# Six retained row groups instead of four in the two-pass adjacency product, with the first panel's tile-turning schedule shifted

A Trainium2 kernel in raw Bass, reviewed for correctness before it was run.

## The reference

~~~python
import numpy as np
import jax
import jax.numpy as jnp
def _softmax(x, axis=-1):
    return jax.nn.softmax(x, axis=axis)
def _gelu(x):
    return jax.nn.gelu(x, approximate=True)
def _silu(x):
    return jax.nn.silu(x)
def _sigmoid(x):
    return jax.nn.sigmoid(x)
def _layernorm(x, axis=-1, eps=1e-05):
    m = jnp.mean(x, axis=axis, keepdims=True)
    v = jnp.var(x, axis=axis, keepdims=True)
    return (x - m) / jnp.sqrt(v + eps)
def _scatter_add(tgt, idx, src, axis=0):
    return tgt.at[idx].add(src)
def _segment_sum(src, seg, n):
    return jax.ops.segment_sum(src, seg, n)
kernel_name = 'mk_adj_preln_d1_adj_r2_b00a43'
def setup_inputs(seed: int=0):
    np.random.seed(seed)
    _w = jnp.asarray
    def _rec_inputs():
        import jax
        import jax.numpy as jnp
        _gk = jax.random.key(seed)
        x = 0.0001732 + 1 * jax.random.normal(jax.random.fold_in(_gk, 1), (5120, 64), jnp.float32)
        _a = jax.random.bernoulli(jax.random.fold_in(_gk, 2), 0.00078125, (5120, 5120))
        _af = _a.astype(jnp.float32)
        _af = _af * jax.random.uniform(jax.random.fold_in(_gk, 3), (5120, 5120), jnp.float32, 0.05, 0.02)
        adj = _af
        return (x, adj)
    x, adj = _rec_inputs()
    def _L0_gnn_setup():
        import jax, jax.numpy as jnp
        import numpy as np
        N_USERS = 2048
        N_ITEMS = 3072
        EMB = 64
        LN_EPS = 1e-05
        key = jax.random.key(seed)
        ks = jax.random.split(key, 10)
        N = N_USERS + N_ITEMS
        ego = jax.random.normal(ks[0], (N, EMB), jnp.float32)
        adj = (jax.random.uniform(ks[1], (N, N), jnp.float32) < 0.01).astype(jnp.float32) * 0.02
        xav = float(np.sqrt(6.0 / (EMB + EMB)))
        W_u = jax.random.uniform(ks[2], (EMB, EMB), jnp.float32, -xav, xav)
        W_i = jax.random.uniform(ks[3], (EMB, EMB), jnp.float32, -xav, xav)
        diag_u = jax.random.uniform(ks[4], (N_USERS,), jnp.float32, 0.99, 1.01)
        diag_i = jax.random.uniform(ks[5], (N_ITEMS,), jnp.float32, 0.99, 1.01)
        par_u = jax.random.uniform(ks[6], (2,), jnp.float32, 0.0, 0.99)
        par_i = jax.random.uniform(ks[7], (2,), jnp.float32, 0.0, 0.99)
        ln_gamma = jnp.ones((EMB,), jnp.float32)
        ln_beta = jnp.zeros((EMB,), jnp.float32)
        return {'ego_embeddings': ego, 'adj': adj, 'W_u': W_u, 'diag_u': diag_u, 'par_u': par_u, 'W_i': W_i, 'diag_i': diag_i, 'par_i': par_i, 'ln_gamma': ln_gamma, 'ln_beta': ln_beta}
    _L0_gnn_all = _L0_gnn_setup()
    _L0_gnn_in = {k: v for k, v in _L0_gnn_all.items() if k in ('W_u', 'diag_u', 'par_u', 'W_i', 'diag_i', 'par_i', 'ln_gamma', 'ln_beta')}
    del _L0_gnn_all
    return {'x': x, 'adj': adj, 'L0_gnn_W_u': _L0_gnn_in['W_u'], 'L0_gnn_diag_u': _L0_gnn_in['diag_u'], 'L0_gnn_par_u': _L0_gnn_in['par_u'], 'L0_gnn_W_i': _L0_gnn_in['W_i'], 'L0_gnn_diag_i': _L0_gnn_in['diag_i'], 'L0_gnn_par_i': _L0_gnn_in['par_i'], 'L0_gnn_ln_gamma': _L0_gnn_in['ln_gamma'], 'L0_gnn_ln_beta': _L0_gnn_in['ln_beta']}
def reference(x, adj, L0_gnn_W_u, L0_gnn_diag_u, L0_gnn_par_u, L0_gnn_W_i, L0_gnn_diag_i, L0_gnn_par_i, L0_gnn_ln_gamma, L0_gnn_ln_beta):
    import jax
    import jax.numpy as jnp
    def _L0_gnn_ref(ego_embeddings, adj, W_u, diag_u, par_u, W_i, diag_i, par_i, ln_gamma, ln_beta):
        import jax, jax.numpy as jnp
        import numpy as np
        N_USERS = 2048
        N_ITEMS = 3072
        EMB = 64
        LN_EPS = 1e-05
        nu = diag_u.shape[0]
        res = ego_embeddings
        ego_u = ego_embeddings[:nu]
        ego_i = ego_embeddings[nu:]
        u = par_u[0] * par_u[1] * (diag_u[:, None] * ego_u @ W_u) + ego_u
        i = par_i[0] * par_i[1] * (diag_i[:, None] * ego_i @ W_i) + ego_i
        e = jnp.concatenate([u, i], axis=0)
        h = adj @ (adj.T @ e)
        mu = jnp.mean(h, axis=-1, keepdims=True)
        var = jnp.var(h, axis=-1, keepdims=True)
        out = (h - mu) * jax.lax.rsqrt(var + LN_EPS) * ln_gamma + ln_beta + res
        return out
    h = jnp.maximum(_layernorm(x, axis=-1), 0.0)
    x = x + _L0_gnn_ref(h, adj, L0_gnn_W_u, L0_gnn_diag_u, L0_gnn_par_u, L0_gnn_W_i, L0_gnn_diag_i, L0_gnn_par_i, L0_gnn_ln_gamma, L0_gnn_ln_beta)
    return x
_drawn_inputs = setup_inputs
def setup_inputs(seed=0):
    import zlib
    import numpy as np
    out = dict(_drawn_inputs(seed))
    spreads = {'L0_gnn_ln_gamma': (1.0, 0.2), 'L0_gnn_ln_beta': (0.0, 0.1)}
    factors = {'L0_gnn_diag_u': 8.0, 'L0_gnn_W_i': 2.767, 'L0_gnn_diag_i': 8.0}
    for name, (base, spread) in spreads.items():
        noise = np.random.default_rng([zlib.crc32(name.encode()), seed]).standard_normal(out[name].shape)
        drawn = base * np.exp(spread * noise) if base else spread * noise
        out[name] = jnp.asarray(drawn.astype(out[name].dtype))
    for name, factor in factors.items():
        out[name] = (out[name] * factor).astype(out[name].dtype)
    return out
~~~

## The kernel before

This version passed the check below.

~~~python
import concourse.bass as bass
from concourse import mybir
from contextlib import ExitStack
def gnn_layer_kernel(nc, x, adj, W_u, diag_u, par_u, W_i, diag_i, par_i, gamma, beta, out):
    fp32 = mybir.dt.float32
    ALU = mybir.AluOpType
    ACT = mybir.ActivationFunctionType
    AX = mybir.AxisListType
    P = 128
    Q = 32
    NQ = P // Q
    N, D = x.shape
    BANK = 512
    ROWS = BANK
    GROUPS = N // ROWS
    PAIRS = GROUPS // 2
    RB = ROWS // P
    WIDTH = 2 * BANK
    PANELS = N // WIDTH
    BLOCKS = WIDTH // P
    SEG = WIDTH // NQ
    RETAINED = 4
    RPAIRS = RETAINED // 2
    SPAIRS = PAIRS - RPAIRS
    RING = 6
    HELD_BACK = RETAINED - 1
    HELD_TILES = BLOCKS // 2
    EARLY = 4
    FIRST_LAG = 4
    USER_GROUPS = diag_u.shape[0] // ROWS
    USER_PAIRS = USER_GROUPS // 2
    USER_BLOCKS = USER_GROUPS * RB
    ALL_BLOCKS = GROUPS * RB
    UB = 2 * RB
    EPS = 1e-5
    ctx = ExitStack()
    with ctx:
        def sb(name, shape, dt=fp32):
            return ctx.enter_context(nc.sbuf_tensor(name, shape, dt))
        def pb(name, shape, dt=fp32):
            return ctx.enter_context(nc.psum_tensor(name, shape, dt))
        def sem(name):
            return ctx.enter_context(nc.semaphore(name))
        panel = sb("panel", [P, GROUPS, RB * WIDTH])
        x_sb = sb("x_sb", [P, ALL_BLOCKS, D])
        e_sb = sb("e_sb", [P, ALL_BLOCKS, D])
        at_ring = sb("at_ring", [P, RING, 2, ROWS])
        tT_sb = sb("tT_sb", [D, WIDTH])
        t_blocks = sb("t_blocks", [P, BLOCKS, D])
        t_strided = sb("t_strided", [P, BLOCKS, D])
        ident = sb("ident", [P, P])
        w_blk = sb("w_blk", [P, 2, P])
        c_blk = sb("c_blk", [P, P])
        cg_blk = sb("cg_blk", [P, P])
        diag_sb = sb("diag_sb", [P, ALL_BLOCKS])
        par_sb = sb("par_sb", [P, 2, 2])
        par_product = sb("par_product", [P, 2, 1])
        gamma_sb = sb("gamma_sb", [P, D])
        beta_sb = sb("beta_sb", [P, D])
        eps_sb = sb("eps_sb", [P, 1])
        root_warm = sb("root_warm", [P, 1])
        stats = sb("stats", [P, 2 * PAIRS, 5, UB])
        h_ps = [pb(f"h_ps{k}", [P, BANK]) for k in range(PAIRS)]
        tT_ps = pb("tT_ps", [P, BANK])
        tr_ps = [pb(f"tr_ps{k}", [P, BANK]) for k in range(2)]
        x_in = [sem(f"x_in{u}") for u in range(PAIRS)]
        diag_in = sem("diag_in")
        affine_in = sem("affine_in")
        w_in = sem("w_in")
        w_zeroed = sem("w_zeroed")
        eps_ready = sem("eps_ready")
        ident_ready = sem("ident_ready")
        c_ready = sem("c_ready")
        centred = sem("centred")
        squared = sem("squared")
        summed = sem("summed")
        rooted = sem("rooted")
        normed = sem("normed")
        root_warmed = sem("root_warmed")
        ego_ready = sem("ego_ready")
        ego_turned = sem("ego_turned")
        egoT_ready = sem("egoT_ready")
        y_ready = sem("y_ready")
        res_summed = sem("res_summed")
        res_ready = sem("res_ready")
        e_ready = sem("e_ready")
        h_zeroed = sem("h_zeroed")
        natural_in = [sem(f"natural_in{g}") for g in range(GROUPS)]
        second_in = [sem(f"second_in{g}") for g in range(GROUPS)]
        t_summed = sem("t_summed")
        tr_filled = sem("tr_filled")
        tr_emptied = sem("tr_emptied")
        tT_ready = sem("tT_ready")
        t_turned = sem("t_turned")
        t_ready = sem("t_ready")
        at_filled = sem("at_filled")
        at_used = sem("at_used")
        h_summed = sem("h_summed")
        hT_ready = sem("hT_ready")
        h_turned = sem("h_turned")
        out_ready = sem("out_ready")
        last_out_ready = sem("last_out_ready")
        out_normed = sem("out_normed")
        out_scaled = sem("out_scaled")
        stored = sem("stored")
        vstep = sem("vstep")
        pstep = sem("pstep")
        def slot_natural(g):
            return panel[:, g, :].rearrange("p (r c) -> p r c", r=RB)
        def slot_columns(g, b):
            return slot_natural(g)[:, :, b * P:(b + 1) * P]
        def slots_second(k, b, halves):
            pair = panel[:, 2 * k + halves.start:2 * k + halves.stop, :].rearrange("p g (m c b) -> p (g m) c b", c=Q, b=BLOCKS)
            return pair[:, :, :, b]
        def work(g, k):
            return panel[:, g, k * BANK:(k + 1) * BANK]
        def rows64(ap):
            return ap.rearrange("p (n d) -> p n d", d=D)
        def by_group(bank):
            return bank[:, :].rearrange("p (r h d) -> p h r d", h=2, d=D)
        def per_row(ap):
            return ap.rearrange("p (n o) -> p n o", o=1).to_broadcast([P, UB, D])
        def per_column(ap):
            return ap.rearrange("p (o d) -> p o d", o=1).to_broadcast([P, UB, D])
        def unit(t, u):
            return t[:, u * UB:(u + 1) * UB, :]
        def load_natural(eng, g, p):
            src = adj[g * ROWS:(g + 1) * ROWS, bass.ds(p * WIDTH, WIDTH)]
            eng.dma_start(slot_natural(g), src.rearrange("(p r) c -> p r c", p=P)).then_inc(natural_in[g], 16)
        def load_second(eng, g, p, quadrants):
            for q in quadrants:
                src = adj[g * ROWS:(g + 1) * ROWS, bass.ds(p * WIDTH + q * SEG, SEG)]
                dst = panel[q * Q:(q + 1) * Q, g, :].rearrange("p (m c) -> p m c", c=SEG)
                eng.dma_start(dst, src.rearrange("(m p) c -> p m c", p=Q)).then_inc(second_in[g], 16)
        EGO_SLOT = GROUPS - 1
        OUT_SLOT = 0
        block = ctx.enter_context(nc.Block())
        @block.sync
        def _(sp):
            def load_x(u):
                src = x[u * 2 * ROWS:(u + 1) * 2 * ROWS, :].rearrange("(g p r) d -> p g (r d)", p=P, r=RB)
                dst = unit(x_sb, u).rearrange("p (g r) d -> p g (r d)", r=RB)
                sp.dma_start(dst, src).then_inc(x_in[u], 16)
            load_x(0)
            load_natural(sp, 0, 0)
            sp.wait_ge(w_zeroed, 1)
            for s, W in enumerate((W_u, W_i)):
                for half in range(2):
                    sp.dma_start(w_blk[half * D:(half + 1) * D, s, half * D:(half + 1) * D], W[:, :]).then_inc(w_in, 16)
            for u in range(1, PAIRS):
                load_x(u)
            for g in range(1, GROUPS):
                if g == EGO_SLOT:
                    sp.wait_ge(e_ready, PAIRS)
                load_natural(sp, g, 0)
            def second_half_of_queue(p):
                for g in range(RETAINED, GROUPS):
                    sp.wait_ge(t_summed, p * GROUPS + (g + 1))
                    load_second(sp, g, p, range(0, NQ // 2))
            with sp.Fori(0, PANELS - 1) as p:
                second_half_of_queue(p)
                for g in range(GROUPS):
                    if g < RETAINED:
                        sp.wait_ge(h_summed, p * RPAIRS + (g // 2 + 1))
                    else:
                        sp.wait_ge(at_filled, p * (SPAIRS * BLOCKS) + (g // 2 - RPAIRS + 1) * BLOCKS)
                    load_natural(sp, g, p + 1)
            second_half_of_queue(PANELS - 1)
            for k in range(PAIRS):
                if k < PAIRS - 1:
                    sp.wait_ge(out_ready, k + 1)
                for half in range(2):
                    if k == PAIRS - 1:
                        sp.wait_ge(last_out_ready, half + 1)
                    g = 2 * k + half
                    dst = out[g * ROWS:(g + 1) * ROWS, :].rearrange("(p r) d -> p (r d)", p=P)
                    src = x_sb[:, g * RB:(g + 1) * RB, :].rearrange("p r d -> p (r d)")
                    sp.dma_start(dst, src).then_inc(stored, 16)
            sp.wait_ge(stored, 16 * 2 * PAIRS)
        @block.gpsimd
        def _(pool):
            pool.memset(w_blk[:, :, :], 0.0).then_inc(w_zeroed, 1)
            pool.memset(ident[:, :], 0.0).then_inc(pstep, 1)
            pool.wait_ge(pstep, 1)
            pool.affine_select(out=ident[:, :], in_=ident[:, :], compare_op=ALU.not_equal, fill=1.0,
                               base=0, pattern=[[-1, P]], channel_multiplier=1).then_inc(ident_ready, 1)
            for u in range(PAIRS):
                pool.wait_ge(ego_ready, u + 1)
                pool.tensor_tensor(unit(x_sb, u), unit(x_sb, u), unit(e_sb, u), ALU.add).then_inc(res_summed, 1)
            pool.wait_ge(affine_in, 16 * 2)
            for u in range(PAIRS):
                pool.wait_ge(res_summed, u + 1)
                pool.tensor_tensor(unit(x_sb, u), unit(x_sb, u), per_column(beta_sb[:, :]),
                                   ALU.add).then_inc(res_ready, 1)
            pool.memset(c_blk[:, :], 0.0).then_inc(pstep, 1)
            pool.wait_ge(pstep, 2)
            for half in range(2):
                pool.memset(c_blk[half * D:(half + 1) * D, half * D:(half + 1) * D], -1.0 / D).then_inc(pstep, 1)
            pool.wait_ge(pstep, 4)
            pool.wait_ge(ident_ready, 1)
            pool.tensor_tensor(c_blk[:, :], c_blk[:, :], ident[:, :], ALU.add).then_inc(pstep, 1)
            pool.wait_ge(pstep, 5)
            pool.tensor_tensor(cg_blk[:, :].rearrange("p (h d) -> p h d", h=2),
                               c_blk[:, :].rearrange("p (h d) -> p h d", h=2),
                               gamma_sb[:, :].rearrange("p (o d) -> p o d", o=1).to_broadcast([P, 2, D]),
                               ALU.mult).then_inc(c_ready, 1)
            for k in range(PAIRS - 1):
                c = rows64(work(OUT_SLOT, k % 2))
                pool.wait_ge(out_normed, 2 * k + 2)
                pool.tensor_tensor(c, c, per_column(gamma_sb[:, :]), ALU.mult).then_inc(out_scaled, 1)
                pool.wait_ge(out_scaled, k + 1)
                pool.tensor_tensor(unit(x_sb, k), unit(x_sb, k), c, ALU.add).then_inc(out_ready, 1)
        @block.scalar
        def _(act):
            for n, par in enumerate((par_u, par_i)):
                act.dma_start(par_sb[:, n, :], par.rearrange("(o n) -> o n", o=1).to_broadcast([P, 2])).then_inc(diag_in, 16)
            for blocks, diag in ((slice(0, USER_BLOCKS), diag_u), (slice(USER_BLOCKS, ALL_BLOCKS), diag_i)):
                act.dma_start(diag_sb[:, blocks].rearrange("p (g r) -> p g r", r=RB),
                              diag.rearrange("(g p r) -> p g r", p=P, r=RB)).then_inc(diag_in, 16)
            act.wait_ge(eps_ready, 1)
            nc.scalar.activation(root_warm[:, :], eps_sb[:, :], ACT.Sqrt).then_inc(root_warmed, 1)
            def squares(n):
                act.wait_ge(centred, n + 1)
                slot = EGO_SLOT if n < PAIRS else OUT_SLOT
                nc.scalar.activation(work(slot, 2 + n % 2), work(slot, n % 2), ACT.Square).then_inc(squared, 1)
            def root(n):
                act.wait_ge(summed, n + 1)
                nc.scalar.activation(stats[:, n, 3, :], stats[:, n, 2, :], ACT.Sqrt,
                                     bias=eps_sb[:, 0:1], scale=1.0 / D).then_inc(rooted, 1)
            def egoT_copy(u):
                act.wait_ge(ego_turned, u + 1)
                if u >= 2:
                    act.wait_ge(y_ready, u - 1)
                nc.scalar.activation(work(EGO_SLOT, 4 + u % 2), h_ps[u][:, :], ACT.Copy).then_inc(egoT_ready, 1)
            for u in range(PAIRS):
                squares(u)
                if u >= 2:
                    egoT_copy(u - 1)
                root(u)
                act.wait_ge(normed, u + 1)
                nc.scalar.activation(unit(e_sb, u), rows64(work(EGO_SLOT, u % 2)), ACT.Relu).then_inc(ego_ready, 1)
                if u == 0:
                    egoT_copy(0)
            egoT_copy(PAIRS - 1)
            for t, v in ((gamma_sb, gamma), (beta_sb, beta)):
                act.dma_start(t[:, :], v.rearrange("(o n) -> o n", o=1).to_broadcast([P, D])).then_inc(affine_in, 16)
            def slot_back(p, g, blocks=range(BLOCKS)):
                for b in blocks:
                    n = g * BLOCKS + b
                    act.wait_ge(tr_filled, p * (RETAINED * BLOCKS) + (n + 1))
                    src = tr_ps[n % 2][:, :].rearrange("c (r s p) -> c s p r", r=RB, s=RB)
                    dst = slot_columns(g, b).rearrange("c s (p r) -> c s p r", r=RB)
                    nc.scalar.activation(dst, src, ACT.Copy).then_inc(tr_emptied, 1)
            def load_second_half(p, g):
                act.wait_ge(t_summed, p * GROUPS + (g + 1))
                load_second(act, g, p, range(NQ // 2, NQ))
            with act.Fori(0, PANELS) as p:
                for g in range(HELD_BACK):
                    slot_back(p, g)
                slot_back(p, HELD_BACK, range(HELD_TILES))
                for g in range(RETAINED, GROUPS - 1):
                    load_second_half(p, g)
                act.wait_ge(t_summed, p * GROUPS + GROUPS)
                nc.scalar.activation(tT_sb[:, BANK:WIDTH], tT_ps[D:P, :], ACT.Copy).then_inc(tT_ready, 1)
                slot_back(p, HELD_BACK, range(HELD_TILES, BLOCKS))
                load_second_half(p, GROUPS - 1)
            def squares_h(k):
                n = PAIRS + k
                act.wait_ge(h_turned, k + 1)
                for half in range(2):
                    for r in range(RB):
                        j = half * RB + r
                        last = nc.scalar.activation(work(OUT_SLOT, 2)[:, j * D:(j + 1) * D],
                                                    by_group(tr_ps[k % 2])[:, half, r, :], ACT.Square,
                                                    accum_out=stats[:, n, 2, j:j + 1])
                last.then_inc(squared, 1)
                act.wait_ge(squared, n + 1)
                nc.scalar.activation(stats[:, n, 3, :], stats[:, n, 2, :], ACT.Sqrt,
                                     bias=eps_sb[:, 0:1], scale=1.0 / D).then_inc(rooted, 1)
            def hT_copy(k):
                if k < RPAIRS:
                    act.wait_ge(h_summed, (PANELS - 1) * RPAIRS + k + 1)
                else:
                    act.wait_ge(at_used, (PANELS - 1) * (SPAIRS * BLOCKS) + (k - RPAIRS + 1) * BLOCKS)
                if k >= 2:
                    act.wait_ge(h_turned, k - 1)
                nc.scalar.activation(work(OUT_SLOT, 4 + k % 2), h_ps[k][:, :], ACT.Copy).then_inc(hT_ready, 1)
            for k in range(PAIRS + 1):
                if k < PAIRS:
                    hT_copy(k)
                if 1 <= k < PAIRS:
                    squares_h(k - 1)
            n = 2 * PAIRS - 1
            act.wait_ge(h_turned, PAIRS)
            nc.scalar.activation(work(OUT_SLOT, 3).rearrange("p (h r d) -> p h r d", h=2, d=D),
                                 by_group(tr_ps[(PAIRS - 1) % 2]), ACT.Square).then_inc(squared, 1)
            act.wait_ge(summed, PAIRS + 1)
            nc.scalar.activation(stats[:, n, 3, :], stats[:, n, 2, :], ACT.Sqrt,
                                 bias=eps_sb[:, 0:1], scale=1.0 / D).then_inc(rooted, 1)
        @block.vector
        def _(dve):
            chain = [0]
            def link(ins):
                chain[0] += 1
                ins.then_inc(vstep, 1)
                dve.wait_ge(vstep, chain[0])
            nc.vector.memset(eps_sb[:, :], EPS).then_inc(eps_ready, 1)
            def centre(n, src, dst):
                link(nc.vector.reduce_sum(stats[:, n, 0, :], src, axis=AX.X))
                link(nc.vector.tensor_scalar(stats[:, n, 1, :], stats[:, n, 0, :], -1.0 / D, None, ALU.mult))
                nc.vector.tensor_tensor(dst, src, per_row(stats[:, n, 1, :]), ALU.add).then_inc(centred, 1)
            def square_sum(n, slot):
                dve.wait_ge(squared, n + 1)
                nc.vector.reduce_sum(stats[:, n, 2, :], rows64(work(slot, 2 + n % 2)), axis=AX.X).then_inc(summed, 1)
            def norm(n, slot):
                dve.wait_ge(rooted, n + 1)
                link(nc.vector.reciprocal(stats[:, n, 4, :], stats[:, n, 3, :]))
                c = rows64(work(slot, n % 2))
                return nc.vector.tensor_tensor(c, c, per_row(stats[:, n, 4, :]), ALU.mult)
            def e_rows(u):
                dve.wait_ge(y_ready, u + 1)
                y = rows64(h_ps[u][:, :])
                scaled = rows64(work(EGO_SLOT, 6))
                if u:
                    dve.wait_ge(e_ready, u)
                link(nc.vector.tensor_tensor(scaled, y, per_row(diag_sb[:, u * UB:(u + 1) * UB]), ALU.mult))
                dve.wait_ge(res_summed, u + 1)
                nc.vector.tensor_tensor(unit(e_sb, u), unit(e_sb, u), scaled, ALU.add).then_inc(e_ready, 1)
                nc.vector.memset(h_ps[u][:, :], 0.0).then_inc(h_zeroed, 1)
            for u in range(PAIRS + 1):
                if u < PAIRS:
                    dve.wait_ge(x_in[u], 16)
                    if u >= 2:
                        dve.wait_ge(ego_ready, u - 1)
                    centre(u, unit(x_sb, u), rows64(work(EGO_SLOT, u % 2)))
                    square_sum(u, EGO_SLOT)
                    norm(u, EGO_SLOT).then_inc(normed, 1)
                if u == 0:
                    dve.wait_ge(diag_in, 16 * 4)
                    link(nc.vector.tensor_tensor(par_product[:, :, :], par_sb[:, :, 0:1], par_sb[:, :, 1:2], ALU.mult))
                    for n, blocks in enumerate((slice(0, USER_BLOCKS), slice(USER_BLOCKS, ALL_BLOCKS))):
                        link(nc.vector.tensor_scalar(diag_sb[:, blocks], diag_sb[:, blocks], par_product[:, n, :],
                                                     None, ALU.mult))
                    e_rows(0)
                if u >= 2:
                    e_rows(u - 1)
            def take_tT(p):
                dve.wait_ge(t_summed, p * GROUPS + GROUPS)
                nc.vector.tensor_copy(tT_sb[:, 0:BANK], tT_ps[0:D, :]).then_inc(tT_ready, 1)
                take_t(p, 0, t_blocks)
            def take_t(p, n, t):
                dve.wait_ge(t_turned, 2 * p + (n + 1))
                nc.vector.tensor_copy(t[:, :, :], rows64(tT_ps[:, :])).then_inc(t_ready, 1)
            def wait_second(p, g):
                dve.wait_ge(second_in[g], p * (16 * NQ) + 16 * NQ)
            def turn_second(p, k, b, halves=slice(0, 2)):
                n = (k - RPAIRS) * BLOCKS + b
                if n >= RING:
                    dve.wait_ge(at_used, p * (SPAIRS * BLOCKS) + (n + 1 - RING))
                turned = nc.vector.transpose(at_ring[:, n % RING, halves, :].rearrange("p g (m c) -> p (g m) c", c=Q),
                                             slots_second(k, b, halves))
                if halves.stop == 2:
                    turned.then_inc(at_filled, 1)
            with dve.Fori(0, PANELS - 1) as p:
                take_tT(p)
                for k in range(RPAIRS, PAIRS):
                    wait_second(p, 2 * k)
                    wait_second(p, 2 * k + 1)
                    for b in range(BLOCKS):
                        if (k, b) == (RPAIRS, EARLY):
                            take_t(p, 1, t_strided)
                        turn_second(p, k, b)
            def scaled_rows(n, bank, half, dst):
                rstd = stats[:, n, 4, half * RB:(half + 1) * RB].rearrange("p (r o) -> p r o", o=1)
                return nc.vector.tensor_tensor(dst.rearrange("p (h r) d -> p h r d", h=2)[:, half, :, :],
                                               by_group(bank)[:, half, :, :], rstd.to_broadcast([P, RB, D]), ALU.mult)
            def norm_h(k):
                n = PAIRS + k
                dve.wait_ge(rooted, n + 1)
                link(nc.vector.reciprocal(stats[:, n, 4, :], stats[:, n, 3, :]))
                if k >= 2:
                    dve.wait_ge(out_ready, k - 1)
                for half in range(2):
                    scaled_rows(n, tr_ps[k % 2], half, rows64(work(OUT_SLOT, k % 2))).then_inc(out_normed, 1)
            last = PANELS - 1
            take_tT(last)
            for k in range(RPAIRS, PAIRS - 1):
                wait_second(last, 2 * k)
                wait_second(last, 2 * k + 1)
                if k == RPAIRS + 1:
                    norm_h(0)
                for b in range(BLOCKS):
                    if (k, b) == (RPAIRS, EARLY):
                        take_t(last, 1, t_strided)
                    turn_second(last, k, b)
            norm_h(1)
            for half in range(2):
                wait_second(last, 2 * k + 2 + half)
                for b in range(RING // 2):
                    turn_second(last, PAIRS - 1, b, slice(half, half + 1))
            for b in range(RING // 2, BLOCKS):
                turn_second(last, PAIRS - 1, b)
            for k in range(2, PAIRS - 1):
                norm_h(k)
            n = 2 * PAIRS - 1
            dve.wait_ge(squared, n + 1)
            nc.vector.reduce_sum(stats[:, n, 2, :], rows64(work(OUT_SLOT, 3)), axis=AX.X).then_inc(summed, 1)
            dve.wait_ge(rooted, n + 1)
            link(nc.vector.reciprocal(stats[:, n, 4, :], stats[:, n, 3, :]))
            dve.wait_ge(h_turned, PAIRS + 1)
            dve.wait_ge(res_ready, PAIRS)
            for half in range(2):
                g = GROUPS - 2 + half
                link(scaled_rows(n, tT_ps, half, rows64(work(OUT_SLOT, 6))))
                nc.vector.tensor_tensor(x_sb[:, g * RB:(g + 1) * RB, :], x_sb[:, g * RB:(g + 1) * RB, :],
                                        rows64(work(OUT_SLOT, 6))[:, half * RB:(half + 1) * RB, :],
                                        ALU.add).then_inc(last_out_ready, 1)
        @block.tensor
        def _(pe):
            def turn_ego(u):
                pe.wait_ge(ego_ready, u + 1)
                for j in range(RB):
                    last = nc.tensor.transpose(h_ps[u][:, j * P:(j + 1) * P],
                                               e_sb[:, u * UB + 2 * j:u * UB + 2 * j + 2, :], ident[:, :])
                last.then_inc(ego_turned, 1)
            def times_W(u):
                pe.wait_ge(egoT_ready, u + 1)
                for j in range(RB):
                    last = nc.tensor.matmul(h_ps[u][:, j * P:(j + 1) * P],
                                            work(EGO_SLOT, 4 + u % 2)[:, j * P:(j + 1) * P],
                                            w_blk[:, 0 if u < USER_PAIRS else 1, :], start=True, stop=True)
                last.then_inc(y_ready, 1)
            def turn_tiles(p, g, blocks):
                for b in blocks:
                    n = g * BLOCKS + b
                    if n >= 2:
                        pe.wait_ge(tr_emptied, p * (RETAINED * BLOCKS) + (n - 1))
                    for rb in range(RB):
                        last = nc.tensor.transpose(tr_ps[n % 2][:, rb * P:(rb + 1) * P],
                                                   slot_columns(g, b)[:, rb, :], ident[:, :])
                    last.then_inc(tr_filled, 1)
            def tiles_beside(g):
                if 1 <= g <= HELD_BACK:
                    return g - 1, range(BLOCKS)
                if g == RETAINED:
                    return HELD_BACK, range(HELD_TILES)
                return None, ()
            def sum_t(p, g, turned, blocks):
                pe.wait_ge(natural_in[g], p * 16 + 16)
                for rb in range(RB):
                    for half in range(2):
                        last = nc.tensor.matmul(tT_ps[half * D:(half + 1) * D, :], e_sb[:, g * RB + rb, :],
                                                slot_natural(g)[:, rb, half * BANK:(half + 1) * BANK],
                                                start=(g == 0 and rb == 0),
                                                stop=(g == GROUPS - 1 and rb == RB - 1))
                    if rb == RB - 1:
                        last.then_inc(t_summed, 1)
                    turn_tiles(p, turned, blocks[len(blocks) * rb // RB:len(blocks) * (rb + 1) // RB])
            def turn_t(columns):
                for b in range(BLOCKS):
                    last = nc.tensor.transpose(tT_ps[:, b * D:(b + 1) * D], columns(b), ident[0:D, 0:D])
                last.then_inc(t_turned, 1)
            def finish_t(p):
                turn_tiles(p, HELD_BACK, range(HELD_TILES, HELD_TILES + 1))
                pe.wait_ge(tT_ready, 2 * p + 2)
                turn_tiles(p, HELD_BACK, range(HELD_TILES + 1, HELD_TILES + 2))
                turn_t(lambda b: tT_sb[:, b * P:(b + 1) * P])
                turn_tiles(p, HELD_BACK, range(HELD_TILES + 2, BLOCKS))
            def rows_of_h(k):
                pe.wait_ge(hT_ready, k + 1)
                if k >= 2:
                    pe.wait_ge(out_normed, 2 * (k - 1))
                if k == 0:
                    pe.wait_ge(c_ready, 1)
                rows = work(OUT_SLOT, 4 + k % 2).rearrange("d (p r) -> d r p", r=RB)
                for matrix, bank in ((c_blk, tr_ps[k % 2]), (cg_blk, tT_ps))[:1 if k < PAIRS - 1 else 2]:
                    for rb in range(RB):
                        last = nc.tensor.matmul(bank[:, rb * P:(rb + 1) * P], rows[:, rb, :], matrix[:, :],
                                                start=True, stop=True)
                    last.then_inc(h_turned, 1)
            def sum_h(p, k, between=None):
                if k == 0:
                    pe.wait_ge(t_ready, 2 * p + 1)
                if k == RPAIRS:
                    pe.wait_ge(t_ready, 2 * p + 2)
                if k < RPAIRS:
                    pe.wait_ge(tr_emptied, p * (RETAINED * BLOCKS) + (2 * k + 2) * BLOCKS)
                for b in range(BLOCKS):
                    if b == BLOCKS // 2 and between is not None:
                        rows_of_h(between)
                    n = (k - RPAIRS) * BLOCKS + b
                    if k >= RPAIRS:
                        pe.wait_ge(at_filled, p * (SPAIRS * BLOCKS) + (n + 1))
                    for half in range(2):
                        if k < RPAIRS:
                            t, tile = t_blocks, slot_columns(2 * k + half, b)
                        else:
                            t, tile = t_strided, at_ring[:, n % RING, half, :]
                        last = nc.tensor.matmul(h_ps[k][half * D:(half + 1) * D, :], t[:, b, :], tile,
                                                start=False, stop=True, skip_group_check=True)
                    if k >= RPAIRS:
                        last.then_inc(at_used, 1)
                if k < RPAIRS:
                    last.then_inc(h_summed, 1)
                if k == 0:
                    turn_t(lambda b: tT_sb[:, :].rearrange("d (c b) -> d c b", b=BLOCKS)[:, :, b])
            pe.wait_ge(ident_ready, 1)
            turn_ego(0)
            pe.wait_ge(w_in, 16 * 4)
            times_W(0)
            for g in range(GROUPS):
                if 1 <= g < PAIRS:
                    turn_ego(g)
                if 2 <= g <= PAIRS:
                    times_W(g - 1)
                if g % 2 == 0:
                    pe.wait_ge(e_ready, g // 2 + 1)
                sum_t(0, g, *tiles_beside(g - FIRST_LAG))
            finish_t(0)
            pe.wait_ge(h_zeroed, PAIRS)
            with pe.Fori(0, PANELS - 1) as p:
                for k in range(PAIRS):
                    sum_h(p, k)
                for g in range(GROUPS):
                    sum_t(p + 1, g, *tiles_beside(g))
                finish_t(p + 1)
            for k in range(PAIRS):
                sum_h(PANELS - 1, k, k - 1 if k else None)
            rows_of_h(PAIRS - 1)
_INS = ['x', 'adj', 'L0_gnn_W_u', 'L0_gnn_diag_u', 'L0_gnn_par_u', 'L0_gnn_W_i', 'L0_gnn_diag_i',
        'L0_gnn_par_i', 'L0_gnn_ln_gamma', 'L0_gnn_ln_beta']
_OUTS = [((5120, 64), 'float32')]
def kernel(**inputs):
    import numpy as _np
    import concourse.bacc as _bacc
    from concourse import mybir as _mybir
    from concourse.bass_utils import run_bass_kernel_spmd as _run
    nc = _bacc.Bacc("TRN2", target_bir_lowering=False, num_devices=1,
                    dynamic_dma_scratch_size=1024)
    arrays, args = {}, []
    for name in _INS:
        a = _np.ascontiguousarray(inputs[name])
        arrays[f"in_{name}_dram"] = a
        args.append(nc.dram_tensor(f"in_{name}_dram", a.shape, _mybir.dt.from_np(a.dtype), kind="ExternalInput").ap())
    for i, (shape, dtype) in enumerate(_OUTS):
        dt = _mybir.dt.from_np(_np.dtype(dtype))
        args.append(nc.dram_tensor(f"out_{i}_dram", shape, dt, kind="ExternalOutput").ap())
    gnn_layer_kernel(nc, *args)
    r = _run(nc, [arrays], core_ids=[0])
    return r.results[0]["out_0_dram"]
~~~

## The change

The kernel streams the adjacency in five panels of 1024 columns, forms adj.T @ e from natural rows, then multiplies back using transposed tiles. Transposed tiles come either from slots kept in SBUF and turned on the tensor engine, or from a second load turned by the vector engine through a ring. The change keeps six of the ten row groups in place rather than four, so only two pairs per panel need the second load and the ring. The first panel starts turning tiles one group earlier so that the sixth retained group still fits beside the sums.

~~~diff
--- before.py
+++ after.py
@@ -18,16 +18,16 @@
     WIDTH = 2 * BANK
     PANELS = N // WIDTH
     BLOCKS = WIDTH // P
     SEG = WIDTH // NQ
-    RETAINED = 4
+    RETAINED = 6
     RPAIRS = RETAINED // 2
     SPAIRS = PAIRS - RPAIRS
     RING = 6
     HELD_BACK = RETAINED - 1
     HELD_TILES = BLOCKS // 2
     EARLY = 4
-    FIRST_LAG = 4
+    FIRST_LAG = 3
     USER_GROUPS = diag_u.shape[0] // ROWS
     USER_PAIRS = USER_GROUPS // 2
     USER_BLOCKS = USER_GROUPS * RB
     ALL_BLOCKS = GROUPS * RB
~~~

## The check

The check is the build for the chip, then a run in the instruction-level simulator with its race detector on. The run must end, and the outputs must be finite and agree with the reference within bounds. The ways it can end:

A. it passes
B. a data race: two accesses to the same memory (SBUF, PSUM or DRAM) that nothing orders, a PSUM bank conflict among them
C. a semaphore race: a wait that different increments can meet, or an increment or clear that is not ordered with a wait and can change what the wait sees
D. deadlock or hang: instructions wait on each other for ever, whether the build finds the cycle, the simulator stops, or the run times out
E. NaN or inf turns up in an output or on the way
F. wrong values: finite, but they differ from the reference by more than the check allows
G. a read of memory that was never written or still holds another tile's data, or an access out of bounds
H. the build refuses the kernel: no space, an operand or instruction that the hardware rules do not allow, or a check of the builder such as low-precision accumulation
I. the chip stops the program with an error

## The review, before the run

**Constants.** GROUPS=10, PAIRS=5, BLOCKS=8, PANELS=5. Now RETAINED=6, RPAIRS=3, SPAIRS=2, HELD_BACK=5, with 48 turned tiles and 16 ring tiles per panel. Buffer shapes do not change.

**Checked and safe**
- `tiles_beside`: g=1..5 turn groups 0..4, g=6 turns half of group 5, and `finish_t` turns the rest. In panel 0, `g - FIRST_LAG` reaches 6 at g=9, so all 48 tiles are turned.
- Panel 0 now turns group 0 beside g=4. ACT reaches `slot_back` after `egoT_copy(4)`, which needs only `turn_ego(4)` (issued before `sum_t(0,4)`) and `y_ready`>=3. There is no cycle.
- `at_ring`: 16 % 6 is not 0, but `n` restarts each panel. `take_tT` waits for `t_summed` of the whole panel, which PE reaches only after all earlier ring reads. Within a panel, `at_used` >= p*16+n-5 guards reuse.
- Slot reloads on SP: slots 0..5 wait for `h_summed` p*3+(g//2+1). Slots 6..9 wait for `at_filled` p*16+8 or p*16+16. Both counts match.
- `second_in`: four DMAs of 16 against a wait of 64 per panel.
- `rows_of_h(0)` writes `tr_ps[0]` inside `sum_h` k=1, which has waited for only 32 of 48 `tr_emptied`. It also waits for `hT_ready`>=1, and `hT_copy(0)` follows every `slot_back` on in-order ACT, so the bank is free.

**Least trusted: the vector engine's last panel.** The row normalisation is threaded through a loop whose bounds depend on RPAIRS:

`for k in range(RPAIRS, PAIRS - 1):` … `if k == RPAIRS + 1: norm_h(0)`

With RPAIRS=2 the loop ran k=2,3 and met the condition at 3. With RPAIRS=3 it runs only k=3, while the condition asks for 4. `norm_h(0)` is never emitted. Afterwards come `norm_h(1)` and `for k in range(2, PAIRS - 1): norm_h(k)`, that is 1, 2 and 3. The trailing `2 * k + 2 + half` still sees k=3, so the second-load waits remain right.

`out_normed` therefore totals 3*2=6. Its consumer on gpsimd is `pool.wait_ge(out_normed, 2 * k + 2)` for k=0..3, which needs 2, 4, 6 and 8.

Tracing the tail:
1. DVE turns ring tiles 0..7; tiles 6 and 7 need `at_used` 64+1 and 64+2, which PE gives before `rows_of_h(2)`. `norm_h(1)` raises `out_normed` to 2.
2. PE passes `rows_of_h(2)`. Pool k=0 also passes and takes `work(OUT_SLOT, 0)`, which holds old adjacency data, into x rows of pair 0. That is finite but wrong. `out_ready`=1.
3. DVE fills tiles 8..15. `norm_h(2)` (`rooted`>=8, `out_ready`>=1) gives 4; PE passes `rows_of_h(3)`; pool k=1 gives `out_ready`=2.
4. `norm_h(3)` gives 6; PE passes `rows_of_h(4)`; pool k=2 gives `out_ready`=3.
5. Pool k=3 waits for 8, and no increment is left. SP stays at `sp.wait_ge(out_ready, k + 1)` with k=3, waiting for 4.

PE, ACT and DVE finish; gpsimd and sync wait for ever. The wrong pair-0 rows are stored, but the run never ends to be compared.

**Could a race be reported first?** The shifted counts remain ordered. `rows_of_h(2)` overwrites `tr_ps[0]` after ACT's `squares_h(0)`, through `rooted`, `norm_h(1)` and `out_normed`. Pool's stray access to `work(OUT_SLOT, 0)` follows PE's reads by the same chain, and `norm_h(2)` waits for `out_ready`>=1 before writing there. `out_normed` has one incrementing engine, so no wait can be met by rival increments. The stray bytes were written earlier, so no unwritten read arises.

**Numerics.** The accumulation merely changes which path supplies pair 2.

Chances: A 1%, B 4%, C 1%, D 90%, E 0%, F 2%, G 1%, H 1%, I 0%.

Forecast: D.

## The result

The version deadlocked.

~~~text
DeadlockException: Deadlock detected!
simulate(): machine quiescent with 7 timeline(s) still parked — deadlock:
  core 0 I-2071: parked on DeviceAcquire { device: Engine { engine: Pool, component: WAIT_STAGE }, role: OTHER, parts: DeviceParts { mask: 65535, mode: 0 } }
  core 0 I-2076: parked on SemWait { wait: SyncWait { sync_type: semaphore, id: 97, ant_name: Some("barrier_Pool_Activation_PE_DVE_SP_release"), wait_mode: sem_ge_imm, wait_value: Some(1), wait_reg: None }, receive_overhead_ns: 4 }
  core 0 I-2078: parked on SemWait { wait: SyncWait { sync_type: semaphore, id: 97, ant_name: Some("barrier_Pool_Activation_PE_DVE_SP_release"), wait_mode: sem_ge_imm, wait_value: Some(1), wait_reg: None }, receive_overhead_ns: 12 }
  core 0 I-2080: parked on SemWait { wait: SyncWait { sync_type: semaphore, id: 97, ant_name: Some("barrier_Pool_Activation_PE_DVE_SP_release"), wait_mode: sem_ge_imm, wait_value: Some(1), wait_reg: None }, receive_overhead_ns: 11 }
  core 0 I-234: parked on SemWait { wait: SyncWait { sync_type: semaphore, id: 157, ant_name: Some("out_ready"), wait_mode: sem_ge_imm, wait_value: Some(4), wait_reg: None }, receive_overhead_ns: 0 }
  core 0 I-292: parked on SemWait { wait: SyncWait { sync_type: semaphore, id: 159, ant_name: Some("out_normed"), wait_mode: sem_ge_imm, wait_value: Some(8), wait_reg: None }, receive_overhead_ns: 35 }
  core 0 I-294: parked on DeviceAcquire { device: Engine { engine: Pool, component: WAIT_STAGE }, role: OTHER, parts: DeviceParts { mask: 65535, mode: 0 } }
  The program has branches, so an instruction said to be still to come may never run.
  Core 0: PL is stuck at I-292 (TensorTensor, kernel.py:210): out_normed (Sem159) is 6 and must be >= 8. Everything found on this core that adds to it has run; DVE I-912 (TensorTensor, kernel.py:375) is the last in program order.
  Core 0: SP is stuck at I-234 (DMACopy, kernel.py:178): out_ready (Sem157) is 3 and must be >= 4. PL I-294 (TensorTensor, kernel.py:212) would add 1, but comes 1 instruction after I-292, where PL is stuck.
  Core 0: ACT is stuck at I-2076 (EventSemaphore, just after kernel.py:298): barrier_Pool_Activation_PE_DVE_SP_release (Sem97) is 0 and must be >= 1. PL I-2085 (EventSemaphore) would add 4, but comes 5 instructions after I-292, where PL is stuck.
  Core 0: PE is stuck at I-2078 (EventSemaphore, just after kernel.py:478): barrier_Pool_Activation_PE_DVE_SP_release (Sem97) is 0 and must be >= 1. PL I-2085 (EventSemaphore) would add 4, but comes 5 instructions after I-292, where PL is stuck.
[cut]
~~~

## The repair

A later version passed the same check. Against the failing version:

~~~diff
--- before.py
+++ after.py
@@ -19,7 +19,7 @@
     PANELS = N // WIDTH
     BLOCKS = WIDTH // P
     SEG = WIDTH // NQ
-    RETAINED = 6
+    RETAINED = 5
     RPAIRS = RETAINED // 2
     SPAIRS = PAIRS - RPAIRS
     RING = 6
@@ -160,8 +160,10 @@
             with sp.Fori(0, PANELS - 1) as p:
                 second_half_of_queue(p)
                 for g in range(GROUPS):
-                    if g < RETAINED:
+                    if g < 2 * RPAIRS:
                         sp.wait_ge(h_summed, p * RPAIRS + (g // 2 + 1))
+                    elif g < RETAINED:
+                        sp.wait_ge(at_used, p * (SPAIRS * BLOCKS) + BLOCKS)
                     else:
                         sp.wait_ge(at_filled, p * (SPAIRS * BLOCKS) + (g // 2 - RPAIRS + 1) * BLOCKS)
                     load_natural(sp, g, p + 1)
@@ -353,7 +355,12 @@
                 nc.vector.tensor_copy(t[:, :, :], rows64(tT_ps[:, :])).then_inc(t_ready, 1)
             def wait_second(p, g):
                 dve.wait_ge(second_in[g], p * (16 * NQ) + 16 * NQ)
-            def turn_second(p, k, b, halves=slice(0, 2)):
+            def second_halves(k):
+                return slice(max(RETAINED - 2 * k, 0), 2)
+            def wait_pair(p, k):
+                for half in range(second_halves(k).start, 2):
+                    wait_second(p, 2 * k + half)
+            def turn_second(p, k, b, halves):
                 n = (k - RPAIRS) * BLOCKS + b
                 if n >= RING:
                     dve.wait_ge(at_used, p * (SPAIRS * BLOCKS) + (n + 1 - RING))
@@ -364,12 +371,11 @@
             with dve.Fori(0, PANELS - 1) as p:
                 take_tT(p)
                 for k in range(RPAIRS, PAIRS):
-                    wait_second(p, 2 * k)
-                    wait_second(p, 2 * k + 1)
+                    wait_pair(p, k)
                     for b in range(BLOCKS):
                         if (k, b) == (RPAIRS, EARLY):
                             take_t(p, 1, t_strided)
-                        turn_second(p, k, b)
+                        turn_second(p, k, b, second_halves(k))
             def scaled_rows(n, bank, half, dst):
                 rstd = stats[:, n, 4, half * RB:(half + 1) * RB].rearrange("p (r o) -> p r o", o=1)
                 return nc.vector.tensor_tensor(dst.rearrange("p (h r) d -> p h r d", h=2)[:, half, :, :],
@@ -385,21 +391,20 @@
             last = PANELS - 1
             take_tT(last)
             for k in range(RPAIRS, PAIRS - 1):
-                wait_second(last, 2 * k)
-                wait_second(last, 2 * k + 1)
+                wait_pair(last, k)
                 if k == RPAIRS + 1:
                     norm_h(0)
                 for b in range(BLOCKS):
                     if (k, b) == (RPAIRS, EARLY):
                         take_t(last, 1, t_strided)
-                    turn_second(last, k, b)
+                    turn_second(last, k, b, second_halves(k))
             norm_h(1)
             for half in range(2):
                 wait_second(last, 2 * k + 2 + half)
                 for b in range(RING // 2):
                     turn_second(last, PAIRS - 1, b, slice(half, half + 1))
             for b in range(RING // 2, BLOCKS):
-                turn_second(last, PAIRS - 1, b)
+                turn_second(last, PAIRS - 1, b, slice(0, 2))
             for k in range(2, PAIRS - 1):
                 norm_h(k)
             n = 2 * PAIRS - 1
@@ -483,8 +488,8 @@
                     pe.wait_ge(t_ready, 2 * p + 1)
                 if k == RPAIRS:
                     pe.wait_ge(t_ready, 2 * p + 2)
-                if k < RPAIRS:
-                    pe.wait_ge(tr_emptied, p * (RETAINED * BLOCKS) + (2 * k + 2) * BLOCKS)
+                if 2 * k < RETAINED:
+                    pe.wait_ge(tr_emptied, p * (RETAINED * BLOCKS) + min(2 * k + 2, RETAINED) * BLOCKS)
                 for b in range(BLOCKS):
                     if b == BLOCKS // 2 and between is not None:
                         rows_of_h(between)
@@ -492,7 +497,7 @@
                     if k >= RPAIRS:
                         pe.wait_ge(at_filled, p * (SPAIRS * BLOCKS) + (n + 1))
                     for half in range(2):
-                        if k < RPAIRS:
+                        if 2 * k + half < RETAINED:
                             t, tile = t_blocks, slot_columns(2 * k + half, b)
                         else:
                             t, tile = t_strided, at_ring[:, n % RING, half, :]
~~~

## Which parts matter

Each of these was run through the same check:

- only the part of the repair at lines 22 to 22 (from `RETAINED = 6`) of the failing version: deadlocked, as before
- only the part of the repair at lines 486 to 495 (from `if k < RPAIRS:`) of the failing version: deadlocked, as before
- the repair without its part at lines 22 to 22 (from `RETAINED = 6`) of the failing version: deadlocked, as before
- the repair without its part at lines 388 to 389 (from `wait_second(last, 2 * k)`) of the failing version: deadlocked, as before
- the repair without its part at lines 486 to 495 (from `if k < RPAIRS:`) of the failing version: read memory that it had not written, or went out of bounds ("RuntimeError: Attempt to read data for sbuf tensor at_ring (id: 9) accessed memory that's uninitialized")

## Why

**Fault.** In the vector engine's last panel, `norm_h(0)` is emitted only under a test inside a loop:

`for k in range(RPAIRS, PAIRS - 1):` … `if k == RPAIRS + 1:` / `norm_h(0)`

PAIRS is 5. With RETAINED = 4, RPAIRS is 2, the loop runs k = 2 and 3, and the test holds at k = 3. With RETAINED = 6, RPAIRS is 3, the loop runs k = 3 only, and the test asks for 4. The Python loop therefore never emits `norm_h(0)`. The later calls, `norm_h(1)` and `for k in range(2, PAIRS - 1):`, emit 1, 2 and 3.

**Arithmetic of the message.** Each `norm_h` makes two increments of `out_normed`, so three calls give 6 instead of 8.

- Pool's closing loop is `for k in range(PAIRS - 1):` with `pool.wait_ge(out_normed, 2 * k + 2)`. It needs 2, 4, 6 and 8.
- Its first three trips pass, so `out_ready` reaches 3. The fourth trip parks.
- The tool says "out_normed (Sem159) is 6 and must be >= 8. Everything found on this core that adds to it has run".
- In the store loop on the sync queue, the trip k = 3 waits for `out_ready` 4. The only instruction that would raise it comes after Pool's parked one: "out_ready (Sem157) is 3 and must be >= 4".
- ACT and PE are past their own work and wait at the closing barrier, which needs Pool.

This is a missing producer, not a cycle. The earlier consumers pass because the count does not say which pair raised it. By the code, Pool's first trip meets its wait through `norm_h(1)` and reads `work(OUT_SLOT, 0)` before any normalised row is written there.

**Repair.** The line that removes this fault is `RETAINED = 5`. RPAIRS becomes 5 // 2 = 2, the loop again reaches k = 3, and `norm_h(0)` is emitted. The repair without that line deadlocked.

That line alone also deadlocked. By the code, an odd count splits a pair: group 4 then has no second load, yet `wait_second(p, 2 * k)` still waits for it at k = 2. The old sync wait for slot 4 would also ask for `h_summed` 2p + 3, which panel p cannot give.

The other parts make the odd count legal:

- Leaving out lines 388 to 389 deadlocked. `wait_second(last, 2 * k)` again waits for group 4.
- Leaving out lines 486 to 495 gave a read of unwritten `at_ring`, since its first half is not filled for the split pair.

None of these bears on the missing call. At RETAINED = 6, `2 * k < RETAINED` equals `k < RPAIRS`, `min(2 * k + 2, RETAINED)` equals `2 * k + 2` for those trips, and `second_halves(k)` gives `slice(0, 2)`. Applying lines 486 to 495 alone deadlocked. `FIRST_LAG = 3` stays in the passing version, and the missing call does not depend on it.

The repair truly emits the missing work, but it steers round the bad value. The test `k == RPAIRS + 1` is still there, and RETAINED = 6 would still fail.

A smaller candidate repair that keeps six groups is to test `if k == PAIRS - 2:`, which is the same trip as before when RPAIRS is 2. It is not run.

**Not settled.** Tool text for the partial deadlocks is not shown, so their causes are read from the code. Whether six retained groups pass once `norm_h(0)` is emitted is not known. The sync wait on `at_used` and the changes inside the vector `Fori` were not tested separately.

## On a chip

It would hang on a chip too: the code emits only six increments of `out_normed`, so Pool's wait for 8 can never be met, and the Trainium skill's page on debugging hangs names unsatisfiable semaphore waits as a kernel-level cause. By the code, pair 0's rows would already have been stored with leftover adjacency data added in place of their normalised rows. No chip run is shown.

## The review in hindsight

The review found the fault and chose the right letter. The deciding step was to evaluate the loop bounds and the guard with the new numbers: "With RPAIRS=3 it runs only k=3, while the condition asks for 4."

It then totalled `out_normed` at 6, set that against Pool's need for 8, and carried the shortfall to the sync queue's wait for 4. The tool printed the same two semaphores and the same four values.

Tracing the tail also settled D against F. Pool's early trips pass on increments meant for other pairs, so pair 0 is wrong before the hang, but the run never reaches the comparison. The forecast that PE and ACT finish agrees with their parking at the closing barrier. No real flaw shows in the steps that the run can test.

## What to carry to other kernels

When a constant that bounds an unrolled loop changes, evaluate every equality test inside that loop and confirm that some trip still meets it; a test that never holds silently drops the work and its increments. Then add up each semaphore's increments and compare them with the largest wait on it. A wait on a bare count can be met by another item's increments, so the parked wait may be several trips after the item that is missing. When a constant that always came in pairs becomes odd, check the loads, the waits and the readers of the split pair together.
